# A change to a kernel

A Trainium2 kernel in raw Bass. Each change is traced through the code before it is run; then its result is given, and at the end why.

## The inputs

The reference program's inputs, by name, type and shape:

~~~text
x: float32 [6250, 256]
src: int32 [200000]
dst: int32 [200000]
edge_attr_128: float32 [200000, 128]
L0_gnn_W_edge: float32 [128, 256]
L0_gnn_b_edge: float32 [256]
L0_gnn_W1: float32 [256, 256]
L0_gnn_b1: float32 [256]
L0_gnn_W2: float32 [256, 256]
L0_gnn_b2: float32 [256]
L0_gnn_eps: float32 []
L0_gnn_gamma: float32 [256]
L0_gnn_beta: float32 [256]
L1_gnn_W: float32 [4, 256, 64]
L1_gnn_att: float32 [4, 128]
~~~

## The kernel

This version passes the check below. Parts that the changes do not touch are left out, as marked.

~~~python
from contextlib import ExitStack
import concourse.bass as bass
from concourse import mybir
ALU = mybir.AluOpType
ACT = mybir.ActivationFunctionType
AX = mybir.AxisListType
F32 = mybir.dt.float32
BF16 = mybir.dt.bfloat16
I32 = mybir.dt.int32
P = 128
NODES = 6250
EDGES = 200000
D = 256
HALF = D // P
EDGE_D = 128
HEADS = 4
HEAD_D = D // HEADS
J = 8
GROUP = P * J
GROUPS = -(-EDGES // GROUP)
EPAD = GROUPS * GROUP
RING = 4
ROUNDS = GROUPS // RING
PAIRS = J // 2
WIN = 128
ROW = D + HEADS
CHUNK = 448
CHUNKS = -(-NODES // CHUNK)
NPAD = CHUNK * CHUNKS
TAIL = NODES - CHUNK * (CHUNKS - 1)
TILES = 4
SUB = CHUNK // TILES
STEPS = CHUNKS // 2
ACC_W = NPAD + WIN
LINE = EPAD // P
BN_EPS = 1e-5
LN_EPS = 1e-5
SLOPE = 0.01
NEG = -1000.0
FAR = -1e30
TINY = 1e-37
FLOOR = -80.0
ES_LIMIT = 19.0
NEG_NEAR = -40.0
PARTS = 3
LAG = 3
WEIGHT_LOADS = 6
def build(nc, t):
    with ExitStack() as ctx:
        def sb(name, shape, dt=F32):
            return ctx.enter_context(nc.sbuf_tensor(name, shape, dt))
        def sem(name):
            return ctx.enter_context(nc.semaphore(name))
        def dram(name, shape, dt=F32):
            return nc.dram_tensor(name, shape, dt).ap()
# ... lines 56 to 64 left out
        edge_room = sb("edge_room", [P, ACC_W])
        edge_in = edge_room[:, 0:RING * GROUP].rearrange("p (r n) -> p r n", r=RING)
        den = edge_room[0:HEADS, :]
        onehot = sb("onehot", [P, 3, J, WIN])
# ... lines 69 to 83 left out
        part_i = sb("part_i", [P, 1], I32)
        part = sb("part", [P, 1])
        ones_row = sb("ones_row", [1, P])
        plan = sb("plan", [1, 3, GROUPS], I32)
# ... lines 88 to 134 left out
        def halves(ap):
            return ap.rearrange("p (k n) -> p k n", k=HALF)
        def carve(room):
            used = [0]
            def take(*shape):
                size = 1
                for n in shape:
                    size *= n
                ap = room[:, used[0]:used[0] + size]
                used[0] += size
                names = "abc"[:len(shape)]
                sizes = dict(zip(names, shape))
                return ap.rearrange(f"p ({' '.join(names)}) -> p {' '.join(names)}", **sizes) if len(shape) > 1 else ap
            return take
# ... lines 149 to 168 left out
        def acc_line(n):
            return flat[:, n * LINE * HEADS:(n + 1) * LINE * HEADS]
        def line_dst(n):
            return spare[:, n * LINE:(n + 1) * LINE].bitcast(I32)
# ... lines 173 to 179 left out
        def score_rows(n):
            return spare[:, n * J * HEADS:(n + 1) * J * HEADS]
        psum = ctx.enter_context(nc.psum_tensor("psum", [P, 8, 512], F32))
# ... lines 183 to 190 left out
        dst_in = sem("dst_in")
        passed = sem("passed")
        consts = sem("consts")
        acc_zeroed = sem("acc_zeroed")
        planned = sem("planned")
        class Layer:
            def __init__(self, n):
                s = lambda name: sem(f"{name}{n}")
                self.idx_in = [s(f"idx_in_{u}_") for u in range(RING)]
                self.rows_in = [s(f"rows_in_{u}_") for u in range(RING)]
                self.edge_in = [s(f"edge_in_{u}_") for u in range(RING)]
                self.edge_done, self.summed, self.msg_ready = s("edge_done"), s("summed"), s("msg_ready")
                self.onehot_ready, self.agg_ready, self.agg_copied = s("onehot"), s("agg"), s("aggc")
# ... lines 204 to 209 left out
                self.dst_in = [s(f"dst_in_{u}_") for u in range(2)] if n else []
        layer0, layer1 = Layer(0), Layer(1)
        half_done, added, bias_ready = sem("half_done"), sem("added"), sem("bias_ready")
        a_sum = sem("a_sum")
        def two(name):
            return [sem(f"{name}{b}_") for b in range(2)]
# ... lines 216 to 238 left out
        def rounds(eng, body, finish_nodes=None, ends=0, begun=False, peeled=0):
            def until(lo, hi):
                with eng.Fori(lo, hi) as n:
                    for u in range(RING):
                        body(n + 1, u, (n + 1) * RING + u)
            def end(n):
                return eng.value_load(node_ends[0:1, ends, bass.ds(n, 1)], min_val=0, max_val=ROUNDS - 1)
            if not begun:
                for u in range(RING):
                    body(0, u, u)
            if finish_nodes is None:
                until(0, ROUNDS - 1 - peeled)
                for n in range(ROUNDS - peeled, ROUNDS):
                    for u in range(RING):
                        body(n, u, n * RING + u)
                return
            chunks = eng.value_load(node_ends[0:1, ends, CHUNKS + 1:CHUNKS + 2], min_val=0, max_val=CHUNKS - 1)
            with eng.If(chunks > 0):
                with eng.Fori(0, chunks) as c:
                    lo, hi = end(c), end(c + 1)
                    with eng.If(hi > lo):
                        until(lo, hi)
                    finish_nodes(c, hi * RING + RING - 1)
            lo = end(chunks)
            with eng.If(lo < ROUNDS - 1):
                until(lo, ROUNDS - 1)
            return chunks
        def last_nodes(eng, finish_nodes, c0):
            with eng.If(c0 < CHUNKS - 1):
                with eng.Fori(c0, CHUNKS - 1) as c:
                    finish_nodes(c, GROUPS)
            finish_nodes(CHUNKS - 1, GROUPS)
        def filled(g):
            return -(-(EDGES - (GROUPS - 1) * GROUP) // J) if isinstance(g, int) and g == GROUPS - 1 else P
        def last_outputs(eng, first_part, rest, last, c0):
            with eng.If(c0 < CHUNKS - 1):
                with eng.Fori(c0, CHUNKS - 1) as c:
                    rest(c)
                    first_part(c + 1)
            last(CHUNKS - 1)
        def first_round(i):
            return isinstance(i, int) and i == 0
        def pass_loads(sp, L, layer, fast=False):
            again = int(layer == 1 and not fast)
            def load_ends(i, u, g):
                of_padding = isinstance(g, int) and g == GROUPS
                base = 0 if of_padding else sp.value_load(plan[0:1, 0, bass.ds(g, 1)], min_val=0, max_val=NODES)
                if not (first_round(i) and g < 2):
                    sp.wait_ge(L.spread_hot, g - 1)
                    sp.sem_inc(passed, 1)
                sp.dma_start(dst_t[:, u % 2, :], t["dst_jp"][g].to_broadcast([P, GROUP])).then_inc(L.dst_in[u % 2], 16)
                if not first_round(i):
                    sp.wait_ge(L.edge_done, g - RING + 1)
                sp.sem_inc(passed, 1)
                sp.dma_start(ed_win[:, u, :], ed_parts[bass.ds(base, WIN), :]).then_inc(L.ed_in[u], 16)
            def load_nodes(c, done):
                sp.wait_ge(a_pe1, HALF * c)
                sp.sem_inc(passed, 1)
                sp.dma_start(x_in[0], t["x_t"][:, :, bass.ds(c * CHUNK, CHUNK)]).then_inc(a_in, 16)
            def body(i, u, g):
                if layer == 0 and first_round(i):
                    return
                if not first_round(i):
                    sp.wait_ge(L.rows_in[u], 16 * J * (i + again))
                if not (fast and first_round(i)):
                    sp.dma_start(idx[:, u, :], t["src_idx"][g]).then_inc(L.idx_in[u], 16)
                if layer == 0:
                    sp.wait_ge(L.edge_done, PAIRS * (g - RING + 1))
                    sp.dma_start(edge_in[:, u, :], t["edge_t"][g]).then_inc(L.edge_in[u], 16)
                elif fast:
                    load_ends(i, u, g)
                else:
                    if not first_round(i):
                        sp.wait_ge(L.group_done, g - RING + 1)
                    sp.dma_start(expo[:, u, :], expo_tab[g]).then_inc(L.edge_in[u], 16)
            rounds(sp, body)
            if layer == 0:
# ... lines 316 to 323 left out
        def gather(L, table, width, u, count=P):
            for j in range(J):
                nc.gpsimd.indirect_dma_start(
                    rows[0:count, u, j, 0:width], None, table,
                    bass.IndirectOffsetOnAxis(ap=idx[0:count, u, j:j + 1], axis=0)).then_inc(L.rows_in[u], 16)
        def pass_gathers(pool, L, layer, begun=False):
            table, width = (t["x"], D) if layer == 0 else (z_tab, ROW)
            again = int(layer == 1 and not begun)
            def body(i, u, g):
                if not first_round(i):
                    pool.wait_ge(L.group_done, g - RING + 1)
                    pool.sem_inc(passed, 1)
                pool.wait_ge(L.idx_in[u], 16 * (i + again) + 16)
                if not first_round(i):
                    pool.sem_inc(passed, 1)
                gather(L, table, width, u, filled(g))
            rounds(pool, body, begun=begun, peeled=1)
        def turn(pe, L, dst_sem):
            pe.sem_inc(passed, 1)
            for k in range(HALF):
                last = pe.transpose(turn_ps[:, k * WIN:(k + 1) * WIN], agg_sb[:, k * P:(k + 1) * P],
                                    ident[:, :])
            if L is layer1:
                last = pe.transpose(turn_ps[0:HEADS, HALF * WIN:(HALF + 1) * WIN], agg_sb[:, D:ROW],
                                    ident[:, :])
            last.then_inc(dst_sem, 1)
# ... lines 350 to 373 left out
            def finish_nodes(c, done):
                act.wait_ge(const_in, 16 * WEIGHT_LOADS)
                for k in range(HALF):
                    act.wait_ge(a_pe1, 2 * c + k + 1)
                    act.activation(x_in[1][:, k, :], banks[bank1 + k][:, 0:CHUNK], ACT.Relu,
                                   bias=cols[:, 0, k:k + 1]).then_inc(a_act1, 1)
                act.wait_ge(a_pe2, c + 1)
                for k in range(HALF):
                    ins = act.activation(node_x[:, k, bass.ds(c * CHUNK, CHUNK)], banks[bank2 + k][:, 0:CHUNK],
                                         ACT.Identity, bias=cols[:, 1, k:k + 1])
                ins.then_inc(a_act2, 1)
            return finish_nodes
        def mlp_dve(dve, variant):
            prev = dve.alloc_register(f"prev_chunk{variant}")
            def statistics(c, n):
                for k in range(HALF):
                    dve.bn_stats(stats[:, k, bass.ds(c, 1), :].rearrange("p a s -> p (a s)"),
                                 node_x[:, k, bass.ds(c * CHUNK, n)])
            def finish_nodes(c, done):
                if isinstance(c, int):
                    dve.wait_ge(a_act2, c)
                    statistics(c - 1, CHUNK)
                    dve.wait_ge(a_act2, c + 1)
                    statistics(c, TAIL)
                else:
                    with dve.If(c > 0):
                        dve.wait_ge(a_act2, c)
                        dve.sem_inc(passed, 1)
                        dve.reg_mov(prev, c - 1)
                        statistics(dve.snap(prev, min_val=0, max_val=CHUNKS - 2), CHUNK)
            return finish_nodes
        def finish_nodes_pe(pe):
            def turn_tiles(x, out):
                for s in range(TILES):
                    for k in range(HALF):
                        last = pe.transpose(psum[0:SUB, out + s // 2, (s % 2) * D + k * P:(s % 2) * D + (k + 1) * P],
                                            x[:, k, s * SUB:(s + 1) * SUB], ident[:, :])
                    if out == 2 and s % 2 == 1:
                        last.then_inc(f_turn, 1)
                if out == 6:
                    last.then_inc(f_xt, 1)
            def turn_dens(x):
                pe.sem_inc(passed, 1)
                for s in range(TILES):
                    last = pe.transpose(turn_ps[0:SUB, s * HEADS:(s + 1) * HEADS], x[:, s * SUB:(s + 1) * SUB],
                                        ident[0:HEADS, 0:HEADS])
                last.then_inc(f_den, 1)
            def x_part(c):
                pe.wait_ge(f_copied, 3 * c + 1)
                pe.wait_ge(f_mv, c)
                turn_tiles(x_c, 6)
            def rest(c):
                pe.wait_ge(f_copied, 3 * c + 2)
                turn_dens(den_c)
                pe.wait_ge(f_copied, 3 * c + 3)
                turn_tiles(sums_c, 2)
                pe.wait_ge(f_read, c + 1)
            def last(c):
                pe.wait_ge(layer1.group_done, GROUPS)
                at = slice(c * CHUNK, (c + 1) * CHUNK)
                turn_dens(den[:, at])
                turn_tiles(acc[:, :, at], 2)
            return x_part, rest, last
        def finish_nodes_act(act, group_done):
            def x_part(c):
                act.wait_ge(f_turn, 2 * c)
                act.copy(x_c, node_x[:, :, bass.ds(c * CHUNK, CHUNK)]).then_inc(f_copied, 1)
            def deviation(c):
                act.activation(table_in[:, 0:1], ln_eps[:, :], ACT.Sqrt)
                act.wait_ge(f_mv, c + 1)
                act.activation(fin_s[0:SUB, :], fin_mv[0:SUB, :, 1], ACT.Sqrt, bias=ln_eps[0:SUB, :]).then_inc(f_std, 1)
                act.wait_ge(f_r, c + 1)
            def scale(tiles):
                for s in tiles:
                    ins = act.activation(out_c[0:SUB, s, :], out_c[0:SUB, s, :], ACT.Identity,
                                         bias=fin_m[0:SUB, s:s + 1], scale=fin_r[0:SUB, s:s + 1])
                ins.then_inc(f_nrm, 1)
            def store(c, tiles):
                act.wait_ge(f_nrm, c + 1)
                act.sem_inc(passed, 1)
                act.dma_start(t["out"][bass.ds(c * CHUNK, tiles * SUB), :].rearrange("(s p) c -> p s c", s=tiles),
                              out_c[0:SUB, 0:tiles, :]).then_inc(f_out, 16)
            def rest(c, done=GROUPS):
                at = bass.ds(c * CHUNK, CHUNK)
                act.wait_ge(group_done, done)
                act.copy(den_c, den[:, at]).then_inc(f_copied, 1)
                act.copy(sums_c, acc[:, :, at]).then_inc(f_copied, 1)
                deviation(c)
                scale(range(TILES))
                act.activation(table_in[:, 1:2], ln_eps[:, :], ACT.Exp)
                store(c, TILES)
            def last(c):
                deviation(c)
                scale(range(2))
                store(c, 2)
            return x_part, rest, last
        def finish_nodes_dve(dve):
            def x_part(c):
                at = c if isinstance(c, int) else bass.ds(c, 1)
                here = ln_mv[0:SUB, c, :, :] if isinstance(c, int) else ln_mv[0:SUB, at, :, :].rearrange(
                    "p c s q -> p (c s) q")
                dve.tensor_copy(fin_ln[0:SUB], here)
                dve.drain()
                dve.wait_ge(f_xt, c + 1)
                for s in range(TILES):
                    x = psum[0:SUB, 6 + s // 2, (s % 2) * D:(s % 2 + 1) * D]
                    dve.tensor_scalar(x, x, fin_ln[0:SUB, s, 0:1], fin_ln[0:SUB, s, 1:2], ALU.subtract, ALU.mult)
# ... lines 481 to 513 left out
            def last(c):
                normalise(c)
                for s in range(2, TILES):
                    dve.tensor_scalar(out_c[0:SUB, s, :], out_c[0:SUB, s, :], fin_r[0:SUB, s:s + 1],
                                      fin_m[0:SUB, s:s + 1], ALU.mult, ALU.add)
                dve.drain().then_inc(f_half, 1)
            return x_part, normalise, last
        def pass_matmuls(pe, L, layer, fast=False):
            if layer == 1:
                x_part, rest, last_part = finish_nodes_pe(pe)
                def finish_nodes(c, done):
                    x_part(c)
                    rest(c)
            else:
                finish_nodes = mlp_pe(pe, L.group_done)
            width = D if layer == 0 else ROW
            msgs = PAIRS if layer == 0 else 2
            def edge_products(i, u, g, pairs):
                for q in pairs:
                    if q == 0:
                        pe.wait_ge(L.edge_in[u], 16 * i + 16)
                    if not (first_round(i) and g == 0):
                        pe.wait_ge(L.summed, PAIRS * (g - 1) + q + 1)
                    for h in range(2):
                        j = 2 * q + h
                        out = banks[q][:, h * D:(h + 1) * D]
                        last = pe.matmul(out, edge_in[:, u, j * P:(j + 1) * P], w_edge[:, :], start=True, stop=True)
                    last.then_inc(L.edge_done, 1)
            def spread_ed(i, u, g):
                pe.wait_ge(L.spread_hot, g + 1)
                pe.wait_ge(L.ed_in[u % RING], 16 * (i + u // RING) + 16)
                for j in range(J):
                    last = pe.matmul(banks[0][:, j * PARTS * HEADS:(j + 1) * PARTS * HEADS],
                                     hot_t[:, j * P:(j + 1) * P], ed_win[:, u % RING, :], start=True, stop=True)
                last.then_inc(L.edge_done, 1)
            def sum_window(hot, u, dst_sem):
                for j in range(J):
                    last = pe.matmul(agg_ps[0:WIN, 0:width], onehot[:, hot, j, :], rows[:, u, j, 0:width],
                                     start=(j == 0), stop=(j == J - 1))
                last.then_inc(dst_sem, 1)
# ... lines 554 to 567 left out
            def sum_first(u, g):
                pe.wait_ge(L.onehot_ready, g + 1)
                pe.wait_ge(L.msg_ready, msgs * (g + 1))
                sum_window(u % 2, u, L.agg_ready)
            def turn_first(g, at_start):
                pe.wait_ge(L.agg_copied, g + 1)
                if not at_start:
                    pe.wait_ge(L.group_done, g)
                turn(pe, L, L.turned)
            def extras(u, g):
                windows = pe.value_load(plan[0:1, 1, bass.ds(g, 1)], min_val=1, max_val=CHUNKS * 8)
                before = pe.value_load(plan[0:1, 2, bass.ds(g, 1)], min_val=0, max_val=1 << 20)
                with pe.If(windows > 1):
                    with pe.Fori(1, windows) as k:
                        pe.wait_ge(L.x_onehot, before + k)
                        sum_window(2, u, L.x_agg)
                        pe.wait_ge(L.x_copied, before + k)
                        turn(pe, L, L.x_turned)
            def body(i, u, g):
                n = g if first_round(i) else RING
                if layer == 0:
                    edge_products(i, u, g, range(PAIRS - 1))
                if n >= 2 and not fast:
                    extras((u - 2) % RING, g - 2)
# ... lines 592 to 598 left out
                if layer == 0:
                    edge_products(i, u, g, range(PAIRS - 1, PAIRS))
                if n >= 1:
                    turn_first(g - 1, n == 1)
# ... lines 603 to 619 left out
        def pass_act(act, L, layer, fast=False):
            width = D if layer == 0 else ROW
            def copy_window(dst_sem):
                act.copy(agg_sb[:, 0:width], agg_ps[0:WIN, 0:width]).then_inc(dst_sem, 1)
            def copy_first(g, at_start):
                act.wait_ge(L.agg_ready, g + 1)
                if not at_start:
                    act.wait_ge(L.group_done, g)
                copy_window(L.agg_copied)
            def extras(g):
                windows = act.value_load(plan[0:1, 1, bass.ds(g, 1)], min_val=1, max_val=CHUNKS * 8)
                before = act.value_load(plan[0:1, 2, bass.ds(g, 1)], min_val=0, max_val=1 << 20)
                with act.If(windows > 1):
                    with act.Fori(1, windows) as k:
                        act.wait_ge(L.x_agg, before + k)
                        copy_window(L.x_copied)
            def body(i, u, g):
                start = first_round(i) and g == 0
                if layer == 0:
                    for q in range(PAIRS):
                        if q == 1 and not start:
                            copy_first(g - 1, first_round(i) and g == 1)
                        act.wait_ge(L.summed, PAIRS * g + q + 1)
                        pair = rows[:, u, 2 * q:2 * q + 2, 0:D]
                        act.activation(pair, pair, ACT.Relu).then_inc(L.msg_ready, 1)
                else:
                    if fast:
                        act.wait_ge(L.scored, g + 1)
                    else:
                        act.wait_ge(L.edge_in[u], 16 * i + 16)
                        act.wait_ge(L.rows_in[u], 16 * J * (i + 2))
                    ins = act.activation(rows[:, u, :, D:ROW], expo[:, u, :].rearrange("p (j h) -> p j h", j=J),
                                         ACT.Exp)
# ... lines 653 to 655 left out
                    if not start and not fast:
                        copy_first(g - 1, first_round(i) and g == 1)
                if not start and not fast:
                    extras(g - 1)
            if layer == 1:
                x_part, rest, last_part = finish_nodes_act(act, L.group_done)
                def finish_nodes(c, done):
                    x_part(c)
                    rest(c, done)
# ... lines 665 to 676 left out
        def pass_vector(dve, L, layer, fast=False):
            window_base = dve.alloc_register(f"window_base{layer}{fast}")
            def score_edges(i, u, g):
# ... lines 680 to 683 left out
                dve.drain()
                dve.wait_ge(L.rows_in[u], 16 * J * (i + 1))
                dve.tensor_tensor(js(score[:, 0, :]), js(score[:, 2, :]), rows[:, u, :, D:ROW], ALU.add)
                dve.tensor_scalar(score[:, 1, :], score[:, 2, :], es_top[:, 0:1], None, ALU.add)
# ... lines 688 to 694 left out
            def add_window(base):
                at = bass.ds(base, WIN)
                last = dve.tensor_tensor(acc[:, :, at], acc[:, :, at],
                                         turn_ps[:, 0:HALF * WIN].rearrange("p (k n) -> p k n", k=HALF), ALU.add)
                if layer == 1:
                    last = dve.tensor_tensor(den[:, at], den[:, at],
                                             turn_ps[0:HEADS, HALF * WIN:(HALF + 1) * WIN], ALU.add)
                return last
            def add_turned(base):
                at = bass.ds(base, WIN)
                dve.tensor_tensor(acc[:, :, at], acc[:, :, at], psum[:, 4:6, 0:WIN], ALU.add)
                dve.tensor_tensor(den[:, at], den[:, at], banks[2][0:HEADS, 0:WIN], ALU.add)
            def make_hot_t(i, u, g):
                dve.wait_ge(L.dst_in[u % 2], 32 * i + 16 * (u // 2) + 16)
                if not (isinstance(g, int) and g == 0):
                    dve.wait_ge(L.edge_done, g)
                for q in range(4):
                    part = slice(q * GROUP // 4, (q + 1) * GROUP // 4)
                    last = dve.tensor_scalar(hot_t[:, part], dst_t[:, u % 2, part], node_at[:, bass.ds(g, 1)], None,
                                             ALU.is_equal)
                last.then_inc(L.spread_hot, 1)
# ... lines 716 to 737 left out
            def offsets(g):
                return dst_off[:, bass.ds(g, 1), :].rearrange("p g j -> p (g j)")
            def make_onehot(hot, off, dst_sem):
                dve.tensor_tensor(onehot[:, hot, :, :], off.unsqueeze(2).to_broadcast([P, J, WIN]),
                                  iota[:, :].unsqueeze(1).to_broadcast([P, J, WIN]), ALU.is_equal).then_inc(dst_sem, 1)
            def make_onehot_psum(hot, off):
                dve.tensor_tensor(onehot[:, hot, :, :], off.unsqueeze(2).to_broadcast([P, J, WIN]),
                                  iota_ps.unsqueeze(1).to_broadcast([P, J, WIN]),
                                  ALU.is_equal).then_inc(L.onehot_ready, 1)
            def body(i, u, g):
                if fast:
                    make_onehot_psum(u % 2, offsets(g))
                else:
                    make_onehot(u % 2, offsets(g), L.onehot_ready)
                if layer == 0:
                    dve.wait_ge(L.rows_in[u], 16 * J * (i + 1))
                    def add_bias(q):
                        pair = rows[:, u, 2 * q:2 * q + 2, 0:D]
                        dve.tensor_tensor(pair, pair, b_edge[:, :].unsqueeze(1).to_broadcast([P, 2, D]), ALU.add)
                    def add_edges(q):
                        dve.wait_ge(L.edge_done, PAIRS * g + q + 1)
                        pair = rows[:, u, 2 * q:2 * q + 2, 0:D]
                        dve.tensor_tensor(pair, pair, banks[q][:, :].rearrange("p (j d) -> p j d", j=2),
                                          ALU.add).then_inc(L.summed, 1)
                    add_bias(0)
                    add_bias(1)
                    dve.drain()
                    add_edges(0)
                    add_bias(2)
                    add_edges(1)
                    add_bias(3)
                    dve.drain()
                    add_edges(2)
                    add_edges(3)
                else:
                    if fast:
                        score_edges(i, u, g)
                    dve.wait_ge(L.summed, g + 1)
                    for q in range(2):
                        js = slice(q * J // 2, (q + 1) * J // 2)
                        z = rows[:, u, js, 0:D].rearrange("p j (h f) -> p j h f", h=HEADS)
                        w = rows[:, u, js, D:ROW]
                        if fast:
                            w = expo_ps[:, q * J * HEADS // 2:(q + 1) * J * HEADS // 2].rearrange(
                                "p (j h) -> p j h", h=HEADS)
                        dve.tensor_tensor(z, z, w.unsqueeze(3).to_broadcast([P, J // 2, HEADS, HEAD_D]),
                                          ALU.mult).then_inc(L.msg_ready, 1)
                if fast and layer == 1:
                    make_hot_t(i, u + 1, g + 1)
                if not (first_round(i) and g == 0):
                    finish((u - 1) % RING, g - 1)
            if fast and layer == 1:
                make_hot_t(0, 0, 0)
            if layer == 1:
                x_part, normalise, last_part = finish_nodes_dve(dve)
                def finish_nodes(c, done):
                    x_part(c)
                    normalise(c)
            else:
                finish_nodes = mlp_dve(dve, int(fast))
            c0 = rounds(dve, body, finish_nodes if fast else None, ends=1)
            if layer == 1:
                x_part(c0 if fast else 0)
            finish(RING - 1, GROUPS - 1)
            if layer == 1:
                last_outputs(dve, x_part, normalise, last_part, c0 if fast else 0)
            else:
                last_nodes(dve, finish_nodes, 0)
        def single0_loads(sp):
            def load_nodes(c, at):
                sp.wait_ge(a_sum, c)
                sp.sem_inc(passed, 1)
                sp.dma_start(x_in[0], t["x_t"][:, :, bass.ds(c * CHUNK, CHUNK)]).then_inc(a_in, 16)
            def body(i, u, g):
                if first_round(i):
                    return
                sp.wait_ge(layer0.rows_in[u], 16 * J * i)
                sp.dma_start(idx[:, u, :], t["src_idx"][g]).then_inc(layer0.idx_in[u], 16)
                sp.wait_ge(half_done, 2 * (g - RING) + 2)
                sp.dma_start(edge_in[:, u, :], t["edge_t"][g]).then_inc(layer0.edge_in[u], 16)
            c0 = rounds(sp, body, load_nodes)
            last_nodes(sp, load_nodes, c0)
        def single0_gathers(pool):
            def body(i, u, g):
                pool.wait_ge(half_done, 2 * (g - RING) + 5)
                pool.sem_inc(passed, 1)
                pool.wait_ge(layer0.idx_in[u], 16 * i + 16)
                pool.sem_inc(passed, 1)
                gather(layer0, t["x"], D, u, filled(g))
            rounds(pool, body, begun=True, peeled=1)
        def single0_matmuls(pe):
            def edge_products(i, u, g, b):
                if b == 0:
                    pe.wait_ge(layer0.edge_in[u], 16 * i + 16)
                if not (first_round(i) and g == 0):
                    pe.wait_ge(added, 2 * g + b - 1)
                for q in range(2):
                    bank = banks[2 * b + q]
                    pe.matmul(bank[:, 0:2 * D], ones_bf[:, :], bias_rhs[:, :], start=True, stop=False)
                    for h in range(2):
                        j = 4 * b + 2 * q + h
                        last = pe.matmul(bank[:, h * D:(h + 1) * D], edge_in[:, u, j * P:(j + 1) * P], w_edge[:, :],
                                         start=False, stop=(h == 1))
                return last
            def sum_half(u, g, b, early):
                if b == 0:
                    pe.wait_ge(layer0.onehot_ready, g + 1)
                    if not early:
                        pe.wait_ge(layer0.agg_copied, g - 1)
                pe.wait_ge(layer0.msg_ready, 2 * g + b + 1)
                for j in range(4 * b, 4 * b + 4):
                    last = pe.matmul(banks[4 + u % 2][:, 0:D], onehot[:, u % 2, j, :], rows[:, u, j, 0:D],
                                     start=(j == 0), stop=(j == J - 1))
                return last
            def turn_window(u, g, early):
                pe.wait_ge(layer0.agg_copied, g + 1)
                if not early:
                    pe.wait_ge(layer0.group_done, g - 1)
                for k in range(HALF):
                    last = pe.transpose(banks[6 + u % 2][:, k * WIN:(k + 1) * WIN], agg_sb[:, k * P:(k + 1) * P],
                                        ident[:, :])
                return last
            def body(i, u, g):
                n = g if first_round(i) else GROUPS
                if n >= 3:
                    turn_window((u - 3) % RING, g - 3, n < 5)
                if n >= 2:
                    sum_half((u - 2) % RING, g - 2, 1, n < 4)
                edge_products(i, u, g, 0).then_inc(half_done, 1)
                if n >= 1:
                    sum_half((u - 1) % RING, g - 1, 0, n < 3)
                edge_products(i, u, g, 1).then_inc(half_done, 1)
            def first_product(c):
                pe.wait_ge(a_sum, c + 1)
                for m in range(HALF):
                    for k in range(HALF):
                        last = pe.matmul(banks[2 + m][:, 0:CHUNK], w1[:, k, m * P:(m + 1) * P],
                                         acc[:, k, bass.ds(c * CHUNK, CHUNK)], start=(k == 0), stop=(k == HALF - 1))
                    last.then_inc(a_pe1, 1)
            def second_product(c):
                pe.wait_ge(a_act1, 2 * c + 2)
                for m in range(HALF):
                    for k in range(HALF):
                        last = pe.matmul(banks[m][:, 0:CHUNK], w2[:, k, m * P:(m + 1) * P], x_in[1][:, k, :],
                                         start=(k == 0), stop=(k == HALF - 1))
                    last.then_inc(a_pe2, 1)
            def finish_nodes(c, at):
                pe.wait_ge(added, 2 * at + 1)
                with pe.If(c > 0):
                    second_product(c - 1)
                pe.wait_ge(added, 2 * at + 2)
                first_product(c)
                pe.wait_ge(a_act2, c + 1)
                pe.wait_ge(a_act1, 2 * c + 2)
            def finish_last(c, at):
                first_product(c)
                pe.wait_ge(a_act2, c + 1)
                second_product(c)
            pe.wait_ge(bias_ready, 1)
            pe.wait_ge(const_in, 16 * WEIGHT_LOADS)
            c0 = rounds(pe, body, finish_nodes)
            u = lambda g: g % RING
            turn_window(u(GROUPS - 3), GROUPS - 3, False)
            sum_half(u(GROUPS - 2), GROUPS - 2, 1, False).then_inc(half_done, 1)
            sum_half(u(GROUPS - 1), GROUPS - 1, 0, False).then_inc(half_done, 1)
            turn_window(u(GROUPS - 2), GROUPS - 2, False).then_inc(half_done, 1)
            sum_half(u(GROUPS - 1), GROUPS - 1, 1, False).then_inc(half_done, 1)
            turn_window(u(GROUPS - 1), GROUPS - 1, False).then_inc(half_done, 1)
            pe.wait_ge(added, 2 * GROUPS)
            with pe.If(c0 > 0):
                second_product(c0 - 1)
            last_nodes(pe, finish_last, c0)
        def single0_act(act):
            def relu(u, g, b):
                act.wait_ge(added, 2 * g + b + 1)
                half = rows[:, u, 4 * b:4 * b + 4, 0:D]
                act.activation(half, half, ACT.Relu).then_inc(layer0.msg_ready, 1)
            def copy_window(u, g, halves):
                act.wait_ge(half_done, halves)
                act.copy(agg_sb[:, 0:D], banks[4 + u % 2][:, 0:D]).then_inc(layer0.agg_copied, 1)
            def body(i, u, g):
                relu(u, g, 0)
                if not (first_round(i) and g < 2):
                    copy_window((u - 2) % RING, g - 2, 2 * g + 1)
                relu(u, g, 1)
            def first_relu(c):
                for k in range(HALF):
                    act.wait_ge(a_pe1, 2 * c + k + 1)
                    act.activation(x_in[1][:, k, :], banks[2 + k][:, 0:CHUNK], ACT.Relu,
                                   bias=cols[:, 0, k:k + 1]).then_inc(a_act1, 1)
            before = act.alloc_register("chunk_before")
            def second_bias(c):
                for k in range(HALF):
                    act.wait_ge(a_pe2, 2 * c + k + 2)
                    ins = act.activation(node_x[:, k, bass.ds(c * CHUNK, CHUNK)], banks[k][:, 0:CHUNK],
                                         ACT.Identity, bias=cols[:, 1, k:k + 1])
                ins.then_inc(a_act2, 1)
            def finish_nodes(c, at):
                with act.If(c > 0):
                    act.reg_mov(before, c - 1)
                    second_bias(act.snap(before, min_val=0, max_val=CHUNKS - 2))
                first_relu(c)
            def finish_last(c, at):
                first_relu(c)
                second_bias(c)
            act.wait_ge(const_in, 16 * WEIGHT_LOADS)
            act.sem_inc(a_act2, 1)
            act.sem_inc(a_pe2, 1)
            c0 = rounds(act, body, finish_nodes)
            copy_window((GROUPS - 2) % RING, GROUPS - 2, 2 * GROUPS + 1)
# ... lines 948 to 952 left out
        def single0_vector(dve):
            def step():
                dve.drain()
            def add_edges(i, u, g, b):
                dve.wait_ge(half_done, 2 * g + b + 1)
                half = rows[:, u, 4 * b:4 * b + 4, 0:D]
                dve.tensor_tensor(half, half, psum[:, 2 * b:2 * b + 2, :].rearrange("p b (j d) -> p (b j) d", j=2),
                                  ALU.add).then_inc(added, 1)
            def make_onehot(u, g):
                n = J
                here = dst_off[:, bass.ds(g, 1), 0:n].rearrange("p g j -> p (g j)")
                dve.tensor_tensor(onehot[:, u % 2, 0:n, :], here.unsqueeze(2).to_broadcast([P, n, WIN]),
                                  iota_turn[(u + 1) % 2].unsqueeze(1).to_broadcast([P, n, WIN]),
                                  ALU.is_equal).then_inc(layer0.onehot_ready, 1)
            def add_window(u, g, halves):
                base = dve.value_load(plan[0:1, 0, bass.ds(g, 1)], min_val=0, max_val=NODES)
                at = bass.ds(base, WIN)
                dve.wait_ge(half_done, halves)
                dve.tensor_tensor(acc[:, :, at], acc[:, :, at],
                                  banks[6 + u % 2][:, 0:HALF * WIN].rearrange("p (k n) -> p k n", k=HALF), ALU.add)
                dve.drain().then_inc(layer0.group_done, 1)
            def body(i, u, g):
                dve.wait_ge(layer0.rows_in[u], 16 * J * (i + 1))
                add_edges(i, u, g, 0)
                make_onehot(u, g)
                if not (first_round(i) and g < 3):
                    add_window((u - 3) % RING, g - 3, 2 * g + 1)
                add_edges(i, u, g, 1)
            prev = dve.alloc_register("prev_chunk_single")
            def add_nodes(c):
                chunk = acc[:, :, bass.ds(c * CHUNK, CHUNK)]
                dve.wait_ge(a_in, 16 * c + 16)
                dve.scalar_tensor_tensor(chunk, x_in[0], eps1[:, 0:1], chunk, ALU.mult, ALU.add).then_inc(a_sum, 1)
            def statistics(c, n):
                for k in range(HALF):
                    dve.bn_stats(stats[:, k, bass.ds(c, 1), :].rearrange("p a s -> p (a s)"),
                                 node_x[:, k, bass.ds(c * CHUNK, n)])
            def earlier_statistics(c, back):
                with dve.If(c > back - 1):
                    dve.wait_ge(a_act2, c + 2 - back)
                    dve.sem_inc(passed, 1)
                    dve.reg_mov(prev, c - back)
                    statistics(dve.snap(prev, min_val=0, max_val=CHUNKS - 2), CHUNK)
            def finish_nodes(c, at):
                add_nodes(c)
                earlier_statistics(c, 2)
            def finish_last(c, at):
                add_nodes(c)
                if isinstance(c, int):
                    dve.wait_ge(a_act2, c + 1)
                    statistics(c - 1, CHUNK)
                else:
                    earlier_statistics(c, 1)
# ... lines 1006 to 1016 left out
        def nodes(c):
            return slice(c * CHUNK, (c + 1) * CHUNK)
        @block.sync
        def _(sp):
            for u in range(RING):
                sp.dma_start(idx[:, u, :], t["src_idx"][u]).then_inc(layer0.idx_in[u], 16)
            for out, of in ((wz[:, :, 0:D], t["wz"]), (att[:, 0, :], t["att_src"].to_broadcast([P, D])),
                            (att[:, 1, :], t["att_dst"].to_broadcast([P, D]))):
# ... lines 1025 to 1032 left out
            for u in range(RING):
                sp.dma_start(edge_in[:, u, :], t["edge_t"][u]).then_inc(layer0.edge_in[u], 16)
            for out, of in ((cols[:, 0, :], t["b1"]), (cols[:, 1, :], t["b2"]),
                            (cols[:, 2, :], t["gamma"]), (cols[:, 3, :], t["beta"]),
# ... lines 1037 to 1040 left out
            with sp.If(one_window < 1):
                pass_loads(sp, layer0, 0)
            with sp.Else():
                single0_loads(sp)
# ... lines 1045 to 1047 left out
            def load_x(c):
                if c >= 4:
                    sp.wait_ge(l_res, c - 3)
                sp.sem_inc(passed, 1)
                sp.dma_start(buf_x[c % 4], t["x_t"][:, :, nodes(c)]).then_inc(l_in[c % 4], 16)
            def table_rows(tab, c):
                return tab[nodes(c), :].rearrange("(s p) c -> p s c", s=TILES)
            for c in range(4):
                load_x(c)
            for u in range(RING):
                sp.wait_ge(layer0.rows_in[u], 16 * J * ROUNDS)
                sp.dma_start(idx[:, u, :], t["src_idx"][u]).then_inc(layer1.idx_in[u], 16)
            for c in range(CHUNKS):
                if c + 4 < CHUNKS:
                    load_x(c + 4)
                sp.wait_ge(l_zc, TILES * (c + 1))
                sp.sem_inc(passed, 1)
                sp.dma_start(table_rows(z_tab, c), z_sb[c % 2][0:SUB, :, 0:ROW]).then_inc(l_zout[c % 2], 16)
                sp.wait_ge(l_split, c + 1)
                sp.sem_inc(passed, 1)
                sp.dma_start(table_rows(ed_parts, c),
                             ed_split[0:SUB, c * TILES:(c + 1) * TILES].rearrange("p s q h -> p s (q h)")).then_inc(
# ... lines 1070 to 1076 left out
            with sp.If(bounded < 1):
                for u in range(RING):
                    sp.wait_ge(layer1.rows_in[u], 16 * J)
                for tab, lo in ((es_tab, 0), (ed_tab, HEADS)):
                    sp.dma_start(tab.rearrange("(s p) c -> p s c", p=SUB),
# ... lines 1082 to 1107 left out
        def _(pool):
# ... lines 1109 to 1115 left out
            for u in range(RING):
                pool.wait_ge(layer0.idx_in[u], 16)
                gather(layer0, t["x"], D, u)
            pool.wait_ge(ends_ready, 1)
            one_window = pool.value_load(single[0:1, 0:1], min_val=0, max_val=1)
            with pool.If(one_window < 1):
                pass_gathers(pool, layer0, 0, begun=True)
            with pool.Else():
                single0_gathers(pool)
            pool.wait_ge(a_pe1, HALF * CHUNKS)
            pool.sem_inc(passed, 1)
            nc.gpsimd.memset(acc[:, :, :], 0.0)
            for c in range(CHUNKS):
                at = slice(c * TILES, (c + 1) * TILES)
                pool.wait_ge(l_zc, TILES * (c + 1))
                pool.sem_inc(passed, 1)
                nc.gpsimd.tensor_copy(score_all[0:SUB, at, :], z_sb[c % 2][0:SUB, :, D:D + 2 * HEADS])
                pool.drain().then_inc(l_es, 1)
                rest = [score_all[0:SUB, at, HEADS:], ed_rest[0:SUB, 0], ed_rest[0:SUB, 1]]
                for q in range(PARTS):
# ... lines 1136 to 1138 left out
                    if q < PARTS - 1:
                        nc.gpsimd.tensor_tensor(rest[q + 1], rest[q], part_q, ALU.subtract)
                        pool.drain()
                pool.sem_inc(l_split, 1)
            pool.drain().then_inc(layer1.acc_zero, 1)
            for b in range(2):
# ... lines 1145 to 1150 left out
            with pool.If(bounded < 1):
                with pool.Fori(0, GROUPS // 2) as i:
                    for u in range(2):
                        g = i * 2 + u
                        pool.wait_ge(s_idx[u], 32 * i + 32)
                        pool.sem_inc(passed, 1)
                        for j in range(J):
                            for n, tab in ((u, es_tab), (2 + u, ed_tab)):
# ... lines 1159 to 1169 left out
        def _(pe):
# ... lines 1171 to 1180 left out
            with pe.If(one_window < 1):
                pass_matmuls(pe, layer0, 0)
                pe.wait_ge(a_act2, CHUNKS)
            with pe.Else():
                single0_matmuls(pe)
                pe.wait_ge(a_act2, CHUNKS + 1)
            def turn_nodes(c):
                pe.wait_ge(l_res, c + 1)
                if c >= 2:
                    pe.wait_ge(l_stat, c - 1)
                for s in range(TILES):
                    at = slice(c * CHUNK + s * SUB, c * CHUNK + (s + 1) * SUB)
                    for k in range(HALF):
                        last = pe.transpose(psum[0:SUB, 6 * (c % 2) + s // 2, (s % 2) * D + k * P:(s % 2) * D + (k + 1) * P],
                                            node_x[:, k, at], ident[:, :])
                last.then_inc(l_turn, 1)
            def project(c):
                for s in range(TILES):
                    at = slice(c * CHUNK + s * SUB, c * CHUNK + (s + 1) * SUB)
                    if c >= 1:
                        pe.wait_ge(l_zc, TILES * (c - 1) + s + 1)
                    for k in range(HALF):
                        last = pe.matmul(psum[0:SUB, 2 + s, 0:D + 2 * HEADS], node_x[:, k, at], wz[:, k, :],
                                         start=(k == 0), stop=(k == 1))
                    last.then_inc(l_z, 1)
# ... lines 1206 to 1230 left out
        def _(act):
# ... lines 1232 to 1235 left out
            with act.If(one_window < 1):
                pass_act(act, layer0, 0)
            with act.Else():
                single0_act(act)
# ... lines 1240 to 1242 left out
            def batch_norm(c):
                if c >= 2:
                    act.wait_ge(l_res, c - 1)
                for k in range(HALF):
                    ins = act.activation(buf_r[c % 2][:, k, :], node_x[:, k, nodes(c)], ACT.Relu,
                                         bias=bn_shift[:, k:k + 1], scale=bn_scale[:, k:k + 1])
                ins.then_inc(l_bn, 1)
            def deviation(c):
                act.wait_ge(l_stat, c + 1)
                act.activation(ln_std[0:SUB, c % 2, :], ln_mv[0:SUB, c, :, 1], ACT.Sqrt,
                               bias=ln_eps[0:SUB, :]).then_inc(l_std, 1)
            def scale_rows(c):
                act.wait_ge(l_rstd, c + 1)
                if c >= 2:
                    act.wait_ge(l_es, c - 1)
                    act.wait_ge(l_zout[c % 2], 16 * (c // 2))
                for s in range(TILES):
                    act.wait_ge(l_z, TILES * c + s + 1)
                    act.activation(z_sb[c % 2][0:SUB, s, :], psum[0:SUB, 2 + s, 0:D + 2 * HEADS], ACT.Copy,
                                   scale=ln_rstd[0:SUB, c % 2, s:s + 1]).then_inc(l_zc, 1)
# ... lines 1263 to 1280 left out
        def _(dve):
            def step(ins=None):
                dve.drain()
            dve.wait_ge(consts, 2)
            dve.tensor_copy(part[:, :], part_i[:, :])
            dve.memset(zero_f[:, :], 0.0)
            dve.drain().then_inc(zero_ready, 1)
# ... lines 1288 to 1327 left out
            dve.memset(node_at[:, GROUPS:], 0.0)
            dve.tensor_scalar(node_at[:, 0:GROUPS], first_f[:, :], part[:, 0:1], None, ALU.add)
            dve.tensor_tensor(plan[:, 1, :], firsts[0:1, 1, :], firsts[0:1, 0, :], ALU.subtract)
            step()
# ... lines 1332 to 1339 left out
            dve.tensor_tensor(plan[:, 2, :], plan_f[:, 2, :], plan_f[:, 0, :], ALU.subtract)
            dve.tensor_scalar(counts[:, :], part[:, :], float(CHUNK), float(CHUNK), ALU.mult, ALU.add)
            step()
            dve.tensor_scalar(is_before, first_f[:, :], counts[:, 0:1], None, ALU.is_lt)
# ... lines 1344 to 1371 left out
            dve.wait_ge(const_in, 16 * WEIGHT_LOADS)
            dve.sem_inc(passed, 1)
            step()
            dve.tensor_scalar(w1x[:, :, :], w1, eps1[:, 0:1], None, ALU.mult).then_inc(w1x_ready, 1)
            one_window = dve.value_load(single[0:1, 0:1], min_val=0, max_val=1)
            with dve.If(one_window < 1):
                pass_vector(dve, layer0, 0)
            with dve.Else():
                single0_vector(dve)
# ... lines 1381 to 1393 left out
            def residual(c):
                dve.wait_ge(l_in[c % 4], 16 * (c // 4) + 16)
                dve.wait_ge(l_bn, c + 1)
                dve.tensor_tensor(node_x[:, :, nodes(c)], buf_x[c % 4], buf_r[c % 2], ALU.add).then_inc(l_res, 1)
            def statistics(c):
                dve.wait_ge(l_turn, c + 1)
                for s in range(TILES):
                    dve.bn_stats(fin_stats[0:SUB, s, :], psum[0:SUB, 6 * (c % 2) + s // 2, (s % 2) * D:(s % 2 + 1) * D])
                step()
                for s in range(TILES):
                    dve.bn_aggr(ln_mv[0:SUB, c, s, :], fin_stats[0:SUB, s, :])
                dve.drain().then_inc(l_stat, 1)
            def deviation(c):
                dve.wait_ge(l_std, c + 1)
                if c >= 2:
                    dve.wait_ge(l_zc, TILES * (c - 1))
                dve.reciprocal(ln_rstd[0:SUB, c % 2, :], ln_std[0:SUB, c % 2, :])
                dve.drain().then_inc(l_rstd, 1)
                dve.tensor_copy(ln_mv[0:SUB, c, :, 1], ln_rstd[0:SUB, c % 2, :])
# ... lines 1413 to 1441 left out
            with dve.If(bounded < 1):
# ... lines 1443 to 1467 left out
                for n in range(2):
                    pen, data, way = ((pen_in, e, slice(None)), (pen_out, f, slice(None, None, -1)))[n]
                    end = (LINE - 1, 0)[n]
                    for h in range(HEADS):
# ... lines 1472 to 1513 left out
def kernel(x, src, dst, edge_attr_128, L0_gnn_W_edge, L0_gnn_b_edge, L0_gnn_W1, L0_gnn_b1, L0_gnn_W2, L0_gnn_b2,
# ... lines 1515 to 1529 left out
    arrays = {
# ... lines 1531 to 1538 left out
        "last": dst_p[GROUP - 1::GROUP].reshape(1, GROUPS),
        "edge_t": edge_p.reshape(GROUPS, P, J, EDGE_D).transpose(0, 3, 2, 1).reshape(GROUPS, EDGE_D, GROUP),
        "x_t": by_half(x_t),
        "w_edge": np.asarray(L0_gnn_W_edge),
# ... lines 1543 to 1552 left out
    for name, a in arrays.items():
        a = np.ascontiguousarray(a)
        feeds[f"in_{name}"] = a
        t[name] = nc.dram_tensor(f"in_{name}", a.shape, mybir.dt.from_np(a.dtype), kind="ExternalInput").ap()
    t["out"] = nc.dram_tensor("out_0", (NODES, D), F32, kind="ExternalOutput").ap()
# ... lines 1558 to 1561 left out
~~~

## The check

Each version is built for the chip and then run in the instruction-level simulator with its race detector on. The run must end, and the outputs must be finite and agree with the reference within bounds. A version can fail by a data race, a semaphore race, a deadlock, NaN or inf, wrong values, a read of memory that it has not written, or a refusal by the build. The simulator fills memory that was never written with NaN and refuses most reads of bytes that still belong to an earlier tile.

## Change 1, to the kernel above

~~~diff
--- before.py
+++ after.py
@@ -814,7 +814,12 @@
                 sp.wait_ge(layer0.rows_in[u], 16 * J * i)
                 sp.dma_start(idx[:, u, :], t["src_idx"][g]).then_inc(layer0.idx_in[u], 16)
                 sp.wait_ge(half_done, 2 * (g - RING) + 2)
-                sp.dma_start(edge_in[:, u, :], t["edge_t"][g]).then_inc(layer0.edge_in[u], 16)
+                ahead = (u + 1) % RING
+                for q in range(PAIRS):
+                    sp.wait_ge(layer0.rows_in[ahead], 16 * (J * (i if ahead else i + 1) - J + 2 * q + 2))
+                    sp.sem_inc(passed, 1)
+                    part = slice(2 * q * P, 2 * (q + 1) * P)
+                    sp.dma_start(edge_in[:, u, part], t["edge_t"][g, :, part]).then_inc(layer0.edge_in[u], 16)
             c0 = rounds(sp, body, load_nodes)
             last_nodes(sp, load_nodes, c0)
         def single0_gathers(pool):
@@ -827,8 +832,11 @@
             rounds(pool, body, begun=True, peeled=1)
         def single0_matmuls(pe):
             def edge_products(i, u, g, b):
-                if b == 0:
-                    pe.wait_ge(layer0.edge_in[u], 16 * i + 16)
+                if first_round(i):
+                    if b == 0:
+                        pe.wait_ge(layer0.edge_in[u], 16)
+                else:
+                    pe.wait_ge(layer0.edge_in[u], 16 * (PAIRS * i - PAIRS + 2 * b + 3))
                 if not (first_round(i) and g == 0):
                     pe.wait_ge(added, 2 * g + b - 1)
                 for q in range(2):
~~~

### Trace

1. The diff, hunk by hunk.
   - Hunk 1, `single0_loads`: the single DMA of `edge_in[:, u, :]` from `t["edge_t"][g]` becomes four DMAs (`PAIRS` = 8 // 2 = 4) of 256 columns each. All increment `layer0.edge_in[u]` by 16. Each is preceded by a wait on `layer0.rows_in[ahead]` and a `sem_inc(passed, 1)`.
   - Hunk 2, `edge_products` in `single0_matmuls`: round 0 still waits for 16 at b = 0. Later rounds wait for `16 * (PAIRS * i - PAIRS + 2 * b + 3)` at both b = 0 and b = 1.

2. Shapes and bytes. `part = slice(2 * q * P, 2 * (q + 1) * P)` gives 0:256, 256:512, 512:768 and 768:1024, which together cover `GROUP` = 1024. `t["edge_t"]` has shape (GROUPS, EDGE_D, GROUP), so `[g, :, part]` is [128, 256], equal to the destination. The local `part` hides the outer SBUF tensor `part` only inside this `body`, where the tensor is not used. No allocation grows. DMA from DRAM to SBUF on the sync queue is legal. A runtime `g` already indexed the same dimension in the removed line.

3. Total counts on `edge_in[u]`. Round 0 is one DMA, so 16 (the prologue loop `for u in range(RING)` writes it). Each later round adds 64. Before round i the completed total is 16 * (4i - 3), and after it 16 * (4i + 1).
   - i = 1: start 16, end 80. Waits: b = 0 gives 48, b = 1 gives 80.
   - i = 10: start 592, end 656. Waits: 624 and 656.
   - Last round: GROUPS = ceil(200000 / 1024) = 196 and ROUNDS = 49, so i = 48: start 2864, end 3088 - 160 = 2928 by the first expression.
   
4. That last line needs checking: 16 * (4·48 - 3) = 16 * 189 = 3024, and 16 * 193 = 3088. So start is 3024, end 3088; waits are 3056 and 3088. The figures 2864 and 2928 are withdrawn. The arithmetic matches the intended two-then-four parts in every round.

5. Can the new `rows_in` waits hang? For u = 0 to 2, `ahead` = u + 1 and the limit at q = 3 is 16 * 8 * i, which finishes round i - 1 of that slot, group 4(i - 1) + u + 1 = g - 3. For u = 3, `ahead` = 0 and the limit is 16 * 8 * (i + 1), round i of slot 0, group 4i = g - 3 again. So sync waits for gathers of group g - 3. Those need `half_done >= 2 * (g - 7) + 5` = 2(g - 5) + 1, the first half product of group g - 5, and the index load of g - 3.
   - For g = 4 that is group 1, gathered in the prologue. For g = 7 it is group 4, whose index load sync issued at g = 4.
   - For the last, g = 195, group 192 needs products of group 190, whose edge data were issued five bodies earlier.
   
   Sync has issued everything these gathers depend on, and they do not need group g's edges. No cycle appears.

6. Is the old edge buffer free before the parts write it? The `sp.wait_ge(half_done, 2 * (g - RING) + 2)` line stays ahead of all four DMAs. The increment to that value sits on the last matmul of `edge_products(i, u, g, 1)` for group g - 4, and the Trainium skill's page on TensorE states that matmuls complete in program order. The overwrite is closed by this wait.

7. Does the wait at b = 0 identify parts 0 and 1? The reader is `edge_in[:, u, j * P:(j + 1) * P]` with j = 4b + 2q + h, so b = 0 reads j = 0 to 3, columns 0:512, which are parts 0 and 1. Its wait at i = 1 is 48: the 16 of round 0 plus any 32 more.
   - Between issuing part 1 and part 2 sync executes `sp.wait_ge(layer0.rows_in[ahead], ...)` and `sp.sem_inc(passed, 1)`. Neither waits on `layer0.edge_in[u]`.
   - The `rows_in` waits concern gathers of group g - 3. Those may already be finished when sync arrives, so all four parts can go out back to back.
   - Nothing makes part 2 or 3 wait for the landing of part 0 or 1.

8. Could sync-queue issue order supply the missing order? The Trainium skill's page on DMA says that completion is not FIFO per issuing engine. A DMA's 16 counts come from engines that finish independently, and two DMAs in flight on one semaphore let a wait pass before the earlier has fully landed. Here part 2's early engine increments can lift the count to 48 while part 0 or 1 still has an engine outstanding. TensorE would then read columns 0:512 of `edge_in` partly stale. The wait for 48 can thus be met by different sets of increments.

9. The wait at b = 1. At i = 1 it is 80, the full total, and the next round's DMAs on this slot are held by `half_done`, which follows both products. Only the full set satisfies it, so this wait is sound, but it comes after the b = 0 matmuls and does not protect them.

10. The new `rows_in` waits have the same form. At i = 1, u = 0, q = 0 the limit is 16 * (8 - 8 + 2) = 32 on `rows_in[1]`, which eight gathers in `gather` increment in flight together. The value 32 can come from any mix of them. No row bytes are read behind this wait, so its effect is pacing only, yet it too is a wait that different increments can meet. The surviving row consumers, such as `dve.wait_ge(layer0.rows_in[u], 16 * J * (i + 1))`, use the full total of 128 per round.

11. Remaining places. `single0_vector` and the rest of `single0_act` are partly left out; the printed waits there use `half_done` and `added`, whose counts the diff does not alter. The other branch, `pass_loads` with `pass_matmuls`, keeps its one DMA per group and its `16 * i + 16` wait, and the branches exclude each other through `one_window`.

12. Weighing. Shapes, totals, buffer reuse and liveness hold. The intermediate thresholds do not: the `rows_in` pacing waits and, with real consequence, the `edge_in` wait at b = 0 fall inside a set of unordered DMA increments on one semaphore. Stale data would depend on timing, but the ambiguous wait exists on every schedule the race detector examines, from round 1 on. The forecast is that the check stops on a semaphore race, ahead of any visible wrong value.

Verdict before the run: it fails with a semaphore race (chance of passing: 8 in 100).

### Result

The version failed with a semaphore race.

~~~text
SemaphoreRace: SP (I-268) waits for semaphore $115 rows_in_1_0 >= 32, which can be met by Pool (I-1274) (incremented it to 16), Pool (I-1277) (incremented it to 32) and also by Pool (I-1292) (incremented it to 112), Pool (I-1295) (incremented it to 128): on hardware the wait may pass after either.
~~~

## Trying a fix

Step 10 found this: `rows_in_1_0 >= 32` is its u = 0, q = 0 limit, met by Pool's increments to 16 and 32 or to 112 and 128. Only the full 128 identifies gathers. Step 8's `edge_in` wait needs mending too: parts 2 and 3 must follow landed parts 0 and 1.

~~~diff
--- before.py
+++ after.py
@@ -816,6 +816,8 @@
                 sp.wait_ge(half_done, 2 * (g - RING) + 2)
                 ahead = (u + 1) % RING
+                sp.wait_ge(layer0.rows_in[ahead], 16 * J * (i if ahead else i + 1))
                 for q in range(PAIRS):
-                    sp.wait_ge(layer0.rows_in[ahead], 16 * (J * (i if ahead else i + 1) - J + 2 * q + 2))
+                    if q == 2:
+                        sp.wait_ge(layer0.edge_in[u], 16 * (PAIRS * i - PAIRS + 3))
                     sp.sem_inc(passed, 1)
                     part = slice(2 * q * P, 2 * (q + 1) * P)
~~~

The row wait now takes all eight gathers, and the slot's next gathers need an index load that sync issues later. At i = 1 sync waits for 48 before part 2, so TensorE's 48 means round 0 plus parts 0 and 1; 80 remains the total. The added wait needs only DMAs already issued, and step 5's bound covers the full row count. A left-out ordering dependence is the main remaining risk. Chance of passing: 88 in 100.

The patched version passed the check.

The run confirms that with full row totals and the landing wait before part 2 the check passes; neither edit was run alone, and the patched version was not run on a chip. The patch cures both kinds of ambiguous wait but adds more order than needed. It gives up the gather-by-gather pacing of parts and the overlap of parts 0 and 1 with parts 2 and 3. A second `edge_in` semaphore per slot, for parts 2 and 3, could keep that overlap.

## Why change 1 failed

The rule comes from the message, and the Trainium skill's page on DMA agrees: with DMAs in flight on one semaphore, a partial count does not tell which have landed. Before the change, `rows_in` was waited for at full rounds of eight gathers, and `edge_in[u]` took one DMA per round.

On a chip an early pass of this wait only changes pacing: no row bytes are read behind it, and `sp.wait_ge(half_done, 2 * (g - RING) + 2)` still guards the overwrite. The same version's PE wait for 48 at i = 1, b = 0 is different: by the DMA page it may let matmuls read stale `edge_in`. It is not in the message and was not reached as a failure in that run. A wait at a partial count is safe where the later increments are ordered after the counted ones.

The trace in hindsight. Step 10 decided it: it computed the very wait in the message. Step 12 gave more weight to the `edge_in` wait, which the message does not name; the reported wait is the pacing one. Steps 10 and 12 also speak of the `rows_in` waits without exception, but the one at q = 3 is for the full total of a round, as step 5 computed, and is not ambiguous.

A false step: step 3, "start 2864, end 2928". Recounted, 16 * 189 = 3024 and 16 * 193 = 3088, as step 4 already says; its waits 3056 and 3088 are right.

The result settles that the checker rejects an ambiguous pacing wait even with no data behind it. The `edge_in` fault of steps 7 and 8 was not shown by a run of its own; it follows from the code and the DMA page, and the patched version orders parts 2 and 3 after the landing of parts 0 and 1. Step 11 is false in one clause: the printed waits of `single0_vector` and `single0_act` are not only on `half_done` and `added`, but also on `layer0.rows_in`, `a_in`, `a_act2`, `a_pe1`, `a_pe2` and `const_in`. The diff does not alter those counts either, so its conclusion stands.

To carry over. When a wait is added at an intermediate count of a semaphore that several DMAs in flight increment, check which sets of increments reach that count, even if the wait only paces. Wait for the full total, order the later DMAs after the wait or after the landing of the counted ones, or pace on a semaphore raised in order by one compute engine.
